# A change to a kernel

A Trainium2 kernel in raw Bass. Each change is traced through the code before it is run; then its result is given, and at the end why.

## The inputs

The reference program's inputs, by name, type and shape:

~~~text
x: float32 [8, 512, 256]
ctx_1024: float32 [8, 64, 256]
mask_BxS2_bf1: bool [8, 64]
mask_Bx1x1xS2_ff1: float32 [8, 1, 1, 64]
mask_SxS2_ik1: int32 [512, 64]
g_xattn: float32 [4]
g_ffn: float32 [4]
L0_xattn_Wq: float32 [256, 256]
L0_xattn_bq: float32 [256]
L0_xattn_Wkv: float32 [256, 512]
L0_xattn_bkv: float32 [512]
L0_xattn_Wo: float32 [256, 256]
L0_xattn_bo: float32 [256]
L0_ffn_gamma_light: float32 [256]
L0_ffn_wq_light: float32 [256, 512]
L0_ffn_wkv_light: float32 [256, 1024]
L0_ffn_wo_light: float32 [512, 256]
L0_ffn_q_routing_token: float32 [256]
L0_ffn_kv_routing_token: float32 [256]
L0_ffn_gamma_heavy: float32 [256]
L0_ffn_wq_heavy: float32 [256, 512]
L0_ffn_wkv_heavy: float32 [1024, 256]
L0_ffn_wo_heavy: float32 [512, 256]
L1_xattn_Wq: float32 [256, 256]
L1_xattn_bq: float32 [256]
L1_xattn_Wk: float32 [256, 256]
L1_xattn_bk: float32 [256]
L1_xattn_Wv: float32 [256, 256]
L1_xattn_bv: float32 [256]
L1_xattn_Wo: float32 [256, 256]
L1_xattn_bo: float32 [256]
L1_ffn_ln_gamma: float32 [256]
L1_ffn_ln_beta: float32 [256]
L1_ffn_fc1_q: int32 [256, 1024]
L1_ffn_fc1_scales: float32 [2, 1024]
L1_ffn_fc1_bias: float32 [1024]
L1_ffn_fc2_q: int32 [1024, 256]
L1_ffn_fc2_scales: float32 [8, 256]
L1_ffn_fc2_bias: float32 [256]
L2_xattn_Wq: float32 [256, 256]
L2_xattn_bq: float32 [256]
L2_xattn_Wk: float32 [256, 256]
L2_xattn_bk: float32 [256]
L2_xattn_Wv: float32 [256, 256]
L2_xattn_bv: float32 [256]
L2_ffn_wf: float32 [256, 256]
L2_ffn_uf: float32 [256, 256]
L2_ffn_bf: float32 [256]
L2_ffn_wi: float32 [256, 256]
L2_ffn_ui: float32 [256, 256]
L2_ffn_bi: float32 [256]
L2_ffn_wc: float32 [256, 256]
L2_ffn_uc: float32 [256, 256]
L2_ffn_bc: float32 [256]
L2_ffn_wo: float32 [256, 256]
L2_ffn_uo: float32 [256, 256]
L2_ffn_bo: float32 [256]
L2_ffn_in_c: float32 [256]
L3_xattn_w_q: float32 [256, 256]
L3_xattn_b_q: float32 [256]
L3_xattn_w_k: float32 [256, 256]
L3_xattn_b_k: float32 [256]
L3_xattn_w_v: float32 [256, 256]
L3_xattn_b_v: float32 [256]
L3_xattn_w_o: float32 [256, 256]
L3_xattn_b_o: float32 [256]
L3_ffn_gate_w: float32 [8, 256]
L3_ffn_rms_w: float32 [256]
L3_ffn_W1: float32 [8, 704, 256]
L3_ffn_W2: float32 [8, 704, 256]
L3_ffn_W3: float32 [8, 256, 704]
~~~

## The kernel

This version passes the check below. Parts that the changes do not touch are left out, as marked.

~~~python
from contextlib import ExitStack
from math import exp
import concourse.bass as bass
from concourse import mybir
import numpy as np
F32 = mybir.dt.float32
BF16 = mybir.dt.bfloat16
I32 = mybir.dt.int32
U8 = mybir.dt.uint8
ALU = mybir.AluOpType
ACT = mybir.ActivationFunctionType
AX_X = mybir.AxisListType.X
P = 128
B, S, D = 8, 512, 256
TB = S // P
NT = B * TB
KD = D // P
SC = 64
NH, HD = 16, 16
HH = NH // KD
NP = HH // 2
G = 4
GR = P // G
VW = HD + 1
LN_EPS = 1e-5
STAGES = ["L0_xattn", "L0_ffn", "L1_xattn", "L1_ffn", "L2_xattn", "L2_ffn", "L3_xattn", "L3_ffn"]
NE, DE = 8, 704
KE = -(-DE // P)
FULL = DE // P
WIDE = 2 * DE
# ... lines 31 to 46 stand in the diff
    out["swap"] = swap
    inv = (f(1.0) / np.power(f(10000.0), np.arange(0, HD, 2, dtype=f) / f(HD))).astype(f)
    for name, n in (("q", S), ("k", SC)):
        pos = (f(10.0) * (np.arange(n, dtype=f) / f(n))).astype(f)
        ang = (inv[(p % HD) // 2][:, None] * pos[None, :]).astype(f)
# ... lines 52 to 57 left out
    out["before"] = (q[:, None] < q[None, :]).astype(f)
    out["ones"] = np.ones((P, P), f)
    out["batch_slot"] = np.broadcast_to((q[:NT] // TB * 256).astype(f)[None, :], (P, NT)).copy()
    out["token"] = (np.arange(TB)[None, :] * P + p[:, None]).astype(f)
    out["region"] = np.broadcast_to((np.arange(NE) * (B * S + P)).astype(f)[None, :], (P, NE)).copy()
# ... lines 63 to 69 stand in the diff
        if name in OF_A_STAGE:
            continue
# ... lines 72 to 87 left out
    def take(self, *shape):
        n = 1
        for s in shape:
            n *= s
        ap = self.tensor[:, self.at:self.at + n]
        self.at += n
        assert self.at <= self.end, (self.at, self.end)
        if len(shape) == 2:
            ap = ap.rearrange("p (a b) -> p a b", b=shape[1])
        elif len(shape) == 3:
            ap = ap.rearrange("p (a b c) -> p a b c", b=shape[1], c=shape[2])
        elif len(shape) == 4:
            ap = ap.rearrange("p (a b c d) -> p a b c d", b=shape[1], c=shape[2], d=shape[3])
        return ap
class Order:
    def __init__(self, eng, sem):
        self.eng, self.sem, self.base, self.k, self.i, self.per = eng, sem, 0, 0, None, 0
    def mark(self, ins):
        ins.then_inc(self.sem, 1)
        self.k += 1
# ... lines 108 to 112 left out
    def settle(self, back=0):
        v = self.base + self.k - back
        self.eng.wait_ge(self.sem, v if self.i is None else self.i * self.per + v)
class Names:
    pass
def flamingo_kernel(nc, T, out, stages):
    ctx = ExitStack()
    with ctx:
# ... lines 121 to 131 left out
            def take(name):
                if len(taken) < len(held):
                    num = held[len(taken)].num
                    nc.release_semaphore(held[len(taken)])
                    held[len(taken)] = nc.alloc_semaphore(name=name, num=num)
                else:
                    held.append(nc.alloc_semaphore(name=name))
                taken.append(held[len(taken)].num)
                numbers[k % 2] = taken
                return held[len(taken) - 1]
# ... lines 142 to 148 left out
        mem = sb("mem", [P, 2 * W_N + A_N])
# ... lines 150 to 156 left out
        PS = ctx.enter_context(nc.psum_tensor("PS", [P, 8, 512], F32))
        def const(name, rows=P):
            at, n = CONST_AT[name]
            return consts[0:rows, at:at + n]
        ident = const("ident")
# ... lines 162 to 168 left out
        x_updated = sem("x_updated")
# ... lines 170 to 172 left out
        dve_order = sem("dve_order")
        act_order = sem("act_order")
        pool_order = sem("pool_order")
        loaded = [sem(f"{name}_weights_loaded") for name in stages]
        plans = []
        for k, name in enumerate(stages):
# ... lines 179 to 181 left out
            if plans:
                plans[-1].next = s
# ... lines 184 to 186 left out
            s.mem = mem
# ... lines 188 to 193 stand in the diff
            s.keys_loaded = sem(f"{name}_keys_loaded") if name.endswith("xattn") and name != "L2_xattn" else None
# ... lines 195 to 205 left out
        def dve_layernorm(dve, order, s, i, last_read=None):
# ... lines 207 to 218 left out
            for t in range(TB):
                dve.tensor_scalar(xn[:, t, :], x_all[:, i * TB + t, :], mean_var[:, t, 0:1], rstd[:, t:t + 1],
                                  ALU.subtract, ALU.mult).then_inc(s.ln_ready, 1)
# ... lines 222 to 230 left out
        def ln_apply(dve, s, i):
            dve.wait_ge(s.rstd_ready, i + 1)
            dve.wait_ge(s.xnT_psum, KD * i)
            for t in range(TB):
                dve.tensor_scalar(xn[:, t, :], x_all[:, i * TB + t, :], mean_var[:, t, 0:1], rstd[:, t:t + 1],
                                  ALU.subtract, ALU.mult).then_inc(s.ln_ready, 1)
        LN_MARKS = 2 * TB
        def stage_start(eng, s):
            if s.entered:
                return
            if not s.handed:
                eng.wait_ge(x_updated, s.x_before)
# ... lines 243 to 247 left out
            if s.k > 0 and plans[s.k - 1].looks_ahead:
                eng.wait_ge(plans[s.k - 1].xnT_ready, KD * (B + 1))
# ... lines 250 to 252 left out
        def pe_transpose_xn(pe, s, i, banks=(0, 1), src=None, ready=None):
            src = xn if src is None else src
# ... lines 255 to 260 left out
        def act_copy_xnT(act, s, i, banks=(0, 1), dst=xnT):
            for k in range(KD):
                act.wait_ge(s.xnT_psum, KD * i + k + 1)
                nc.scalar.activation(dst[:, k, :], PS[:, banks[k], :], ACT.Copy).then_inc(s.xnT_ready, 1)
        env = Names()
        env.LN_MARKS, env.PS, env.act_copy_xnT, env.const = LN_MARKS, PS, act_copy_xnT, const
        env.ctx2T, env.dve_layernorm, env.ident, env.mean_var = ctx2T, dve_layernorm, ident, mean_var
# ... lines 268 to 270 left out
        env.x_updated, env.xn, env.xnT, env.zeros_ready = x_updated, xn, xnT, zeros_ready
        env.x_loaded = x_loaded
        env.pool_order, env.ln_stats, env.ln_variance, env.ln_apply = pool_order, ln_stats, ln_variance, ln_apply
# ... lines 274 to 281 left out
        def _(sp):
            for k, s in enumerate(plans):
                if k > 0:
                    sp.wait_ge(x_updated, NT * k)
# ... lines 286 to 289 left out
                if k == 0:
                    for dst, src in s.first_loads:
                        sp.dma_start(dst, src).then_inc(s.keys_loaded, 16)
                    load_x(sp, 0)
                    for dst, src in s.loads:
                        sp.dma_start(dst, src).then_inc(s.weights_loaded, 16)
                    for b in range(1, B):
                        load_x(sp, b)
# ... lines 298 to 304 stand in the diff
                if s.name == "L1_ffn":
# ... lines 306 to 308 left out
                if s.sync_program:
# ... lines 310 to 325 left out
        def _(act):
# ... lines 327 to 330 left out
            act.dma_start(tg[:, 0:4], T["g_xattn"].rearrange("(a n) -> a n", a=1).broadcast_to([P, 4])).then_inc(gates_loaded, 16)
            act.dma_start(tg[:, 4:8], T["g_ffn"].rearrange("(a n) -> a n", a=1).broadcast_to([P, 4])).then_inc(gates_loaded, 16)
            act.wait_ge(gates_loaded, 32)
            nc.scalar.activation(tg[:], tg[:], ACT.Tanh).then_inc(gates_ready, 1)
            for k in range(KD):
                act.wait_ge(ctx_psum, k + 1)
                src = PS[:, k, :].rearrange("p (b s) -> p b s", s=SC)
                for e in range(2):
                    nc.scalar.activation(ctx2T[:, k, :, e * SC:(e + 1) * SC], src, ACT.Copy).then_inc(ctx_ready, 1)
# ... lines 340 to 367 left out
def plan_xattn(s, T, sem, small):
    L = s.name[:2]
    s.rope, s.masked = L == "L0", L in ("L0", "L1")
# ... lines 371 to 377 stand in the diff
    s.first_loads += [weight(s.wk, "wk"), (s.bk, n["bk"]), (s.of_head, T["table_of_head8" if s.rope else "table_of_head4"])]
    if s.rope:
        s.rotary = {n: take(w) for n, w in zip(ROTARY, (S, S, SC, SC))}
        s.first_loads += [(s.rotary[n], T["table_" + n]) for n in ("cos_k", "sin_k")]
    if s.masked:
# ... lines 383 to 386 left out
        s.first_loads.append((s.mask_u8 if s.rope else s.mask, mask.rearrange("a b s -> a (b s)").broadcast_to([P, B * SC])))
        s.first_loads.append((s.mask_of_key_u8 if s.rope else s.mask_of_key, T["mask_of_key_L0" if s.rope else "mask_of_key_L1"]))
    s.loads += [weight(s.wq, "wq"), (s.bq, n["bq"])]
# ... lines 390 to 400 stand in the diff
    s.gbo = take(D)
# ... lines 402 to 408 stand in the diff
    if s.masked:
# ... lines 410 to 413 left out
    if s.rope:
        s.raw, s.rot2 = take(KD, S), take(KD, S)
    s.handed = s.previous if L != "L0" else None
    s.stats_in_turn = {0: (2,), 1: (3, 4), 2: (5, 6, 7)} if L == "L3" else {0: (2, 3, 4), 1: (5, 6), 2: (7,)}
    s.of_turn = tuple(reversed(range(B))) if L == "L1" else tuple(range(B))
# ... lines 419 to 431 stand in the diff
def wait_for(eng, sem, value):
    if not (isinstance(value, int) and value <= 0):
        eng.wait_ge(sem, value)
def all_turns(eng, turn, order=None, marks=0):
# ... lines 436 to 444 left out
    turn(B, 0, ahead=False, drain=True)
BANK_O, BANK_DEN, BANK_M = 4, 5, 6
def routing_bank(b):
# ... lines 448 to 453 stand in the diff
    for f in range(KD):
# ... lines 455 to 489 left out
    def scores(b, f):
        if f == 0:
            pe.wait_ge(s.sems["q_roped"] if s.rope else s.sems["q_ready"], b + 1 if s.rope else KD * (b + 1))
        if b <= 1:
            wait_for(pe, s.sems["max_ready"], 2 * b + f)
        wait_for(pe, s.sems["exp_ready"], 2 * (b - 1) + f)
        qT = s.qT[:, b % 3, f, :]
        if s.masked:
            for g in range(G):
                row = s.mask_row[g * GR:g * GR + 1, :].rearrange("a (o b s) -> a o b s", o=1, s=SC)[:, :, s.of_turn[b]:s.of_turn[b] + 1, :]
                nc.tensor.matmul(PS[:, g, :], s.ones_row[g * GR:g * GR + 1, :],
                                 row.rearrange("a o b s -> a (o b) s").broadcast_to([1, HH, SC]), start=True, stop=False)
        for t in range(TB):
            for g in range(G):
                r = slice(g * GR, (g + 1) * GR)
                out = PS[:, g, :].rearrange("p (h t k) -> p h t k", h=2, t=TB)[:, :, t, :]
                last = nc.tensor.matmul(out, qT[r, t * P:(t + 1) * P], s.kbd[r, s.of_turn[b], f, :].rearrange("p (h k) -> p h k", h=2),
# ... lines 507 to 520 stand in the diff
        pe.wait_ge(s.sems["max_ready"], after)
        for g in range(G):
            r = slice(g * GR, (g + 1) * GR)
# ... lines 524 to 536 stand in the diff
                                    start=True, stop=True)
        last.then_inc(s.sems["pv_psum"], 1)
    def denominators(b, f):
        wait_for(pe, s.sems["recip_ready"], KD * b + f)
        if s.front:
# ... lines 542 to 549 stand in the diff
        for f in range(KD):
            last = nc.tensor.matmul(PS[:, BANK_M + 1 - t // 2, (t % 2) * D:(t % 2 + 1) * D], s.o[:, b % 2, f, t * P:(t + 1) * P],
                                    s.wo[:, f, :], start=f == 0, stop=f == KD - 1)
        if t % 2 == 1:
            last.then_inc(s.sems["y_psum"], 1)
# ... lines 555 to 573 left out
    def ranks(b):
        pe.wait_ge(m.sems["picked"], b + 1)
        if b + 3 < B:
            pe.wait_ge(s.sems["maxT_ready"], b + 4)
        pe.wait_ge(s.sems["recip_ready"], min(KD * (b + 2) + 1, KD * B))
        wait_for(pe, m.sems["ranks_ready"], b)
        out = PS[:, BANK_DEN, 0:(TB + 1) * NE]
        nc.tensor.matmul(out, e.const("before"), m.picked[:, TB * NE:(2 * TB + 1) * NE], start=True, stop=False)
# ... lines 582 to 585 left out
    pe.wait_ge(s.weights_loaded, 16 * len(s.loads))
# ... lines 587 to 591 left out
    for n in range(B + 1 if s.front else s.turns):
        now, before, old, route, place = turn_of(s, n)
# ... lines 594 to 601 left out
        if n == B + 1 and s.next.name == "L1_ffn":
            pe.wait_ge(e.sems_cleared, s.next.k - 1)
            ffn1_front_pe(pe, e, s.next, 0)
        if n + 1 < B:
# ... lines 606 to 609 left out
            if not s.front:
                wait_for(pe, s.sems["maxT_ready"], n)
            wait_for(pe, e.x_updated, s.x_before + TB * (n - 2) if n > 2 else 0)
# ... lines 613 to 630 left out
        def banks_free():
# ... lines 632 to 636 left out
            else:
                wait_for(pe, e.x_updated, s.x_before + TB * min(n - 2, B) if n > 2 else 0)
        if not s.rope:
            banks_free()
# ... lines 641 to 661 stand in the diff
            if route:
                pe.wait_ge(m.sems["lr_ready"], n - 2)
            project_out(n - 2, 2)
            project_out(n - 2, 3)
        if route:
            ranks(n - 3)
    if s.front:
        values(B - 1, 1)
        denominators(B - 1, 1)
        pe.wait_ge(e.x_updated, s.x_before + TB * (B - 1))
# ... lines 672 to 681 left out
EARLY_UNITS = B - 1
def plan_units(s, T, sem, small):
# ... lines 684 to 693 left out
    u.sems = {n: sem(f"{s.name}_unit_{n}") for n in ("summed", "mean", "squared", "scaled", "ready", "product", "dot", "dots")}
    u.stored = [sem(f"{s.name}_unit_stored{h}") for h in range(2)]
# ... lines 696 to 702 stand in the diff
            sp.dma_start(e.xn[:], u.rows[0]).then_inc(s.next.parts[0].sems["loaded"], 16)
# ... lines 704 to 711 left out
def sum_of_products(act, e, u, b):
    for t in range(TB):
        act.wait_ge(u.sems["product"], b + 1)
        tile = u.unit[:, b % 2, t, :]
        e.nc.scalar.activation(tile, tile, ACT.Copy, accum_out=u.raw[:, b * TB + t:b * TB + t + 1]).then_inc(u.sems["dot"], 1)
# ... lines 717 to 725 left out
def xattn_act(act, order, e, s):
    PS, nc = e.PS, e.nc
    handed = s.handed if s.front else None
# ... lines 729 to 734 left out
    def copy_xnT(b, k):
        act.wait_ge(s.xnT_psum, KD * b + k + 1)
        wait_for(act, s.sems["q_psum"], KD * b)
        nc.scalar.activation(e.xnT[:, k, :], PS[:, BANK_M + k, :], ACT.Copy).then_inc(s.xnT_ready, 1)
    def query(b, f):
# ... lines 740 to 743 left out
        nc.scalar.activation(s.raw[:, f, :] if s.rope else s.qT[:, b % 3, f, :], PS[:, BANK_M + f, :], ACT.Identity,
                             bias=s.bq[:, f:f + 1]).then_inc(s.sems["q_ready"], 1)
    def exponentials(b, f):
# ... lines 747 to 755 stand in the diff
    def copy_yT(b):
# ... lines 757 to 763 left out
    def copy_lr(b):
        act.wait_ge(m.sems["lr_psum"], b + 1)
        wait_for(act, m.sems["picked"], b - 1)
        nc.scalar.activation(m.logits[:, b % 2, :], PS[:, logits_bank(b), 0:TB * NE], ACT.Copy).then_inc(m.sems["lr_ready"], 1)
    def copy_ranks(b):
        act.wait_ge(m.sems["ranks_psum"], b + 1)
        wait_for(act, m.sems["slots"], b - 1)
        nc.scalar.activation(m.ranks[:, b % 2, :], PS[:, BANK_DEN, 0:(TB + 1) * NE], ACT.Copy).then_inc(m.sems["ranks_ready"], 1)
# ... lines 772 to 797 left out
    def unit_sums(b):
        act.wait_ge(e.x_updated, s.x_before + TB * (b + 1))
# ... lines 800 to 819 left out
    act.wait_ge(s.weights_loaded, 16 * len(s.loads))
# ... lines 821 to 826 left out
            tail_tanh(act, e, handed, b)
# ... lines 828 to 840 stand in the diff
            for f in range(KD):
                query(n + 1, f)
        if u and 0 <= n - 3 < EARLY_UNITS:
            unit_sums(n - 3)
        if u and 0 <= n - 4:
            unit_rows(act, e, u, n - 4)
# ... lines 847 to 857 stand in the diff
        if u and 0 <= n - 4 < EARLY_UNITS - 2:
# ... lines 859 to 861 left out
        if route:
            ratios(n - 3)
# ... lines 864 to 869 stand in the diff
        copy_lr(B - 2)
# ... lines 871 to 878 left out
def xattn_dve(dve, order, e, s):
    PS = e.PS
    handed = s.handed if s.front else None
    def stats(b):
        if s.k == 0:
            dve.wait_ge(e.x_loaded[min(b, 2)], 16 * (B - 2) if b >= 2 else 16)
        if handed:
            dve.wait_ge(e.x_updated, s.x_before - NT + TB * (b + 1))
# ... lines 887 to 894 left out
    def apply(b):
        dve.wait_ge(s.rstd_ready, b + 1)
        wait_for(dve, s.xnT_psum, KD * b)
        for t in range(TB):
            n = b * TB + t
            dve.tensor_scalar(e.xn[:, t, :], e.x_all[:, s.of_turn[b] * TB + t, :], s.mean_var[:, n, 0:1], s.rstd[:, n:n + 1],
                              ALU.subtract, ALU.mult).then_inc(s.ln_ready, 1)
# ... lines 902 to 941 left out
    def place_values(p):
        dve.wait_ge(s.sems["v_psum"], p + 1)
        dve.wait_ge(s.sems["zeroed"], 2)
        src = PS[:, BANK_O + p % 2, :].rearrange("p (b j e d) -> p b j e d", b=2, e=2, d=HD)
        dst = s.vbd[:, 2 * p:2 * p + 2, :].rearrange("p b (j e d) -> p b j e d", e=2, d=HD)
# ... lines 947 to 951 left out
    def rotate(b):
# ... lines 953 to 956 left out
        for f in range(KD):
            dve.wait_ge(s.sems["swap_psum"], KD * (b + 1) + f + 1)
            dve.tensor_tensor(s.rot2[:, f, :], PS[:, BANK_M + f, :], s.rotary["sin_q"], ALU.mult).then_inc(s.sems["swap_read"], 1)
        order.settle()
        dve.wait_ge(s.sems["swap_read"], KD * (b + 1))
        dve.tensor_tensor(rot, rot, s.rot2, ALU.add).then_inc(s.sems["q_roped"], 1)
# ... lines 963 to 976 stand in the diff
            dve.wait_ge(s.sems["y_psum"], 2 * b + t // 2 + 1)
            tile = e.x_all[:, s.of_turn[b] * TB + t, :]
            dve.scalar_tensor_tensor(tile, PS[:, BANK_M + 1 - t // 2, (t % 2) * D:(t % 2 + 1) * D], s.gate, tile, ALU.mult, ALU.add)\
                .then_inc(e.x_updated, 1)
# ... lines 981 to 1006 left out
    def shares(b):
# ... lines 1008 to 1011 left out
        dve.reciprocal(m.share[:, b % 2, :], m.share[:, b % 2, :]).then_inc(m.sems["share_ready"], 1)
    def pick_experts(b):
# ... lines 1014 to 1021 left out
        dve.tensor_tensor(m.diff[:, b % 2, :], m.top[:, :, 1], m.top[:, :, 0], ALU.subtract).then_inc(m.sems["diff_ready"], 1)
# ... lines 1023 to 1038 left out
    def norm_stats(b):
        dve.wait_ge(e.x_updated, s.x_before + TB * (b + 1))
# ... lines 1041 to 1064 left out
    dve.wait_ge(s.weights_loaded, 16 * len(s.loads))
# ... lines 1066 to 1069 left out
    dve.tensor_scalar(s.gbo, s.bo, s.gate, None, ALU.mult).then_inc(s.sems["setup"], 1)
    dve.wait_ge(s.sems["zeroed"], 2)
# ... lines 1072 to 1075 left out
    for n in range(B + 1 if s.front else s.turns):
        now, before, old, route, place = turn_of(s, n)
# ... lines 1078 to 1085 left out
        if handed and n == 0:
            for b in range(4, 6):
# ... lines 1088 to 1101 stand in the diff
            ffn1_weights(dve, order, e, early, n - 4)
        if n == 0:
# ... lines 1104 to 1108 left out
        if s.handed and not handed and n == 1:
            add_back(dve, e, s.handed, B - 1)
            dve.wait_ge(s.handed.sems["merged"], TB * B)
            dve.sem_inc(e.x_updated, NT)
        if s.rope and n + 1 < B:
            rotate(n + 1)
        if early and n == B - 1:
            ffn1_first_norm(dve, order, e, early, 0)
# ... lines 1117 to 1123 stand in the diff
            apply(n + 2)
        if route:
            pick_experts(n - 3)
        if old:
            add_out(n - 2)
# ... lines 1129 to 1134 stand in the diff
        add_out(B - 1)
        norm_stats(B - 1)
# ... lines 1137 to 1143 left out
def xattn_pool(pool, order, e, s):
# ... lines 1145 to 1153 left out
            order.settle()
            nc.gpsimd.tensor_scalar(m.xn_shift[:, c], m.xn_shift[:, c], -1.0, None, ALU.mult).then_inc(m.sems["xn_shift"], 1)
# ... lines 1156 to 1162 stand in the diff
        for b in range(2, 5):
# ... lines 1164 to 1171 left out
    def add_bias(b):
        pool.wait_ge(s.ln_ready, TB * (b + 1))
        tiles = e.x_all[:, s.of_turn[b] * TB:(s.of_turn[b] + 1) * TB, :]
        nc.gpsimd.tensor_tensor(tiles, tiles, s.gbo.rearrange("p (o d) -> p o d", o=1).broadcast_to([P, TB, D]),
                                ALU.add).then_inc(s.sems["biased"], 1)
# ... lines 1177 to 1220 left out
    def fold_gamma(w):
        c = s.next
        pool.wait_ge(c.weights_loaded, 16 * len(c.loads))
        for k in range(KD):
            g = c.gamma[w][:, k:k + 1]
            for matrix, times in ((c.wk, D ** 0.5), (c.wv, D ** 0.5), (c.wq, D ** 0.5 * CD ** -0.5)):
                nc.gpsimd.tensor_scalar(matrix[w][:, k, :], matrix[w][:, k, :], g, times, ALU.mult, ALU.mult)\
                    .then_inc(c.sems["setup"], 1)
    if u:
        add_bias(0)
# ... lines 1231 to 1242 stand in the diff
                product(pool, e, u, n - 4)
            if n == B:
                dots(pool, e, u, n - 4)
            if 0 <= n - 3 < EARLY_UNITS and n != B + 1:
# ... lines 1247 to 1261 left out
    for n in range(B + 1 if s.front else s.turns):
        now, before, old, route, place = turn_of(s, n)
# ... lines 1264 to 1271 left out
        if place:
            if now:
                pool.wait_ge(s.sems["scores"], 2 * n + 2)
            scatter(n - 4, 0, 3)
            if before:
                pool.wait_ge(s.sems["shifted_psum"], 2 * n)
# ... lines 1278 to 1290 left out
    take = s.w.take
# ... lines 1292 to 1300 left out
    take = s.a.take
# ... lines 1302 to 1306 left out
    s.sems = {n: sem(f"{s.name}_{n}") for n in (
        "setup", "var2_ready", "rstd2_ready", "hn_ready", "up_psum", "y_ready", "down_psum", "residual", "added")}
    s.handed = s.previous
    s.pe, s.act, s.dve, s.pool = ffn1_pe, ffn1_act, ffn1_dve, ffn1_pool
def ffn1_front_pe(pe, e, s, i):
    e.pe_transpose_xn(pe, s, i, src=s.hn, ready=s.sems["hn_ready"])
def ffn1_pe(pe, e, s):
    PS, nc = e.PS, e.nc
# ... lines 1315 to 1368 left out
    PS, nc = e.PS, e.nc
# ... lines 1370 to 1437 left out
    PS = e.PS
# ... lines 1439 to 1502 left out
    take = s.w.take
# ... lines 1504 to 1512 left out
    take = s.a.take
# ... lines 1514 to 1522 left out
    s.maxes, s.sums, s.scale = take(TB), take(TB), take(TB)
    s.probsT = take(TB, P)
    s.handed = s.previous
    s.sems = {n: sem(f"{s.name}_{n}") for n in (
        "k_psum", "k_ready", "qk_psum", "qk_ready", "v_psum", "v_ready", "scores", "shifted_ready",
        "exp_ready", "pT_psum", "pT_ready", "out_psum")}
# ... lines 1529 to 1546 left out
        last = e.nc.tensor.matmul(e.PS[:, 4 + f % 2, :], lhsT, s.kT[:, k, :], start=k == 0, stop=k == KD - 1)
# ... lines 1548 to 1560 left out
    e.pe_transpose_xn(pe, s, j, src=s.rows)
# ... lines 1562 to 1572 left out
    last.then_inc(s.sems["scores"], 1)
def xattn2_turn_probs(pe, e, s, j):
    pe.wait_ge(s.sems["exp_ready"], j + 1)
    wait_for(pe, s.sems["pT_ready"], j)
    for t in range(TB):
        last = e.nc.tensor.transpose(e.PS[0:SC, X2_BANK_PT, t * P:(t + 1) * P], s.probs[:, t, :], e.ident)
# ... lines 1579 to 1582 left out
        last = e.nc.tensor.matmul(e.PS[:, bank + t // 2, t % 2 * D:(t % 2 + 1) * D], s.probsT[0:SC, t, :], s.v[0:SC, OF_SLOT[j], :],
                                  start=True, stop=True)
# ... lines 1585 to 1597 left out
    wait_for(act, s.sems["scores"], j)
    e.act_copy_xnT(act, s, j, dst=s.rowsT)
# ... lines 1600 to 1602 left out
    e.nc.scalar.activation(s.probs, s.sc, ACT.Exp).then_inc(s.sems["exp_ready"], 1)
# ... lines 1604 to 1644 left out
    dve.wait_ge(s.sems["scores"], j + 1)
# ... lines 1646 to 1657 left out
    dve.wait_ge(s.sems["exp_ready"], j + 1)
# ... lines 1659 to 1727 left out
    take = s.w.take
    s.wx = [take(KD, D) for _ in GATES]
    s.wc = [take(KD, D) for _ in GATES]
    s.wo, s.uo = take(KD, D), take(KD, D)
    s.w.at = s.previous.previous.w.at
    s.bg = take(3, KD)
    s.bo, s.c0 = take(D), take(KD)
# ... lines 1735 to 1741 left out
    take = s.a.take
# ... lines 1743 to 1746 left out
    s.last = take(TB, D)
    s.var_ready, s.rstd_ready, s.ln_ready, s.xnT_psum, s.xnT_ready = (
        s.own_sem(f"{s.name}_own_{n}") for n in ("var_ready", "rstd_ready", "ln_ready", "xnT_psum", "xnT_ready"))
    s.sems = {n: s.own_sem(f"{s.name}_{n}") for n in (
        "gate_psum", "gate_ready", "c_ready", "own_psum", "own_ready", "last_psum", "last_ready", "sum_ready", "pool_sum", "tanh_ready")}
# ... lines 1752 to 1769 left out
        last = e.nc.tensor.matmul(e.PS[:, t // 2, (t % 2) * D:(t % 2 + 1) * D], e.xnT[:, k, t * P:(t + 1) * P],
                                  s.wo[:, k, :], start=k == 0, stop=k == KD - 1)
    last.then_inc(s.sems["own_psum"], 1)
def ffn2_pe(pe, e, s):
    PS, nc = e.PS, e.nc
# ... lines 1775 to 1819 left out
        last = e.PS[:, 2:4, :].rearrange("p b (t d) -> p (b t) d", d=D)
# ... lines 1821 to 1867 left out
SLOT_ROWS = NE * RE + NE * P
# ... lines 1869 to 1871 left out
    m.T = T
# ... lines 1873 to 1886 left out
    m.pos, m.next, m.ahead = c.take(TB * NE), c.take(NE), c.take(NE)
    m.none, m.region_end = c.take(NE), c.take(NE)
    m.diff, m.ratio, m.share = c.take(2, TB), c.take(2, TB), c.take(2, TB)
    m.weight = c.take(TB)
# ... lines 1891 to 1894 left out
    m.sems = {n: sem(f"{s.name}_{n}") for n in (
        "norm_var", "norm_rstd", "norm_ready", "y_ready", "residual", "yT_psum", "yT_ready", "lr_psum", "lr_ready",
        "xn_shift", "diff_ready", "ratio_ready", "share_ready", "picked", "ranks_psum", "ranks_ready", "slots", "meta_ready")}
# ... lines 1898 to 1911 left out
def plan_moe(s, T, sem, small):
    s.stores = True
    s.T = T
    s.front = f = s.previous.front
# ... lines 1916 to 1918 left out
    s.expert_loads = [(s.experts[:, (e + 2) % NE, :], T["L3_ffn_experts"][e]) for e in range(NE)]
    s.loads = s.expert_loads[:2]
# ... lines 1921 to 1930 left out
    s.weight, s.part, s.token = c.take(4), c.take(4), c.take(4).bitcast(mybir.dt.uint32)
    s.sems = {n: sem(f"{s.name}_{n}") for n in (
        "tiles_ready", "weights_ready", "rowT_psum", "rowT_ready", "up_psum", "gate_psum", "silu_ready", "meta_part", "meta_ready",
        "h_ready", "y_psum", "y_copied")}
    s.row_loaded_s = [sem(f"{s.name}_row_loaded{n}") for n in range(4)]
    s.expert_loaded_s = [s.own_sem(f"{s.name}_expert_loaded{n}") for n in range(2, NE)]
    s.experts_here, s.added_s = [s.own_sem(f"{s.name}_{n}") for n in ("experts_here", "added")]
    s.early_sync_program, s.sync_program = moe_early_sync, moe_sync
# ... lines 1939 to 1946 left out
    m.row = [s.mem[:, 0:ROW_N]] + [xn[:, k * ROW_N:(k + 1) * ROW_N] for k in range(3)]
# ... lines 1948 to 1952 left out
    return e.x_all[:, NT:NT + TB, :].rearrange("p t d -> p (t d)").rearrange("p (k n) -> p k n", k=KD)
# ... lines 1954 to 1960 stand in the diff
        sp.dma_start(*s.expert_loads[x]).then_inc(s.expert_loaded_s[x - 2], 16)
# ... lines 1962 to 1964 left out
    sp.wait_ge(s.weights_loaded, 32)
    sp.sem_inc(s.experts_here, 1)
    for x in range(2, NE):
        if x == NE - 1:
            sp.wait_ge(s.row_loaded_s[2], 16)
            sp.dma_start(*s.expert_loads[7]).then_inc(s.expert_loaded_s[5], 16)
        sp.wait_ge(s.expert_loaded_s[x - 2], 16)
        sp.sem_inc(s.experts_here, 1)
def all_scattered(eng, f, batches):
    for k in range(Y_BUFS):
        eng.wait_ge(f.scattered_s[k], 16 * 2 * TB * len(range(k, batches, Y_BUFS)))
# ... lines 1976 to 1979 left out
    PS, nc = e.PS, e.nc
# ... lines 1981 to 2015 left out
        last.then_inc(s.sems["y_psum"], 1)
# ... lines 2017 to 2026 left out
def moe_act(act, order, e, s):
    PS, nc = e.PS, e.nc
    m = moe_buffers(e, s)
    f = s.front
    def load(j):
# ... lines 2032 to 2038 left out
        row = act.value_load(s.tile_row[0:1, j:j + 1], min_val=0, max_val=SLOT_ROWS - P)
# ... lines 2040 to 2052 left out
        wait_for(act, s.sems["y_psum"], j - 1)
# ... lines 2054 to 2060 left out
        act.wait_ge(s.sems["y_psum"], j + 1)
# ... lines 2062 to 2078 left out
def moe_dve(dve, order, e, s):
    PS = e.PS
# ... lines 2081 to 2139 left out
    def weigh(j):
        row, r = m.row[j % 4], slice(j % 4, j % 4 + 1)
# ... lines 2142 to 2167 left out
NQ = 256
# ... lines 2169 to 2172 left out
NR = B * NQ
def plan_colt(s, T, sem, small):
    s.T = T
    take = s.w.take
    s.wq, s.wk, s.wv, s.wo, s.gamma = [], [], [], [], []
    for part in ("light", "heavy"):
# ... lines 2179 to 2188 left out
    take = s.a.take
    s.kT, s.qT, s.v = take(2, S), take(2, S), take(3, TB, P)
    s.probs, s.probsT = take(2, 2, S), take(2, 2, S)
# ... lines 2192 to 2198 left out
    s.earlier = s.a.take(TB, S)
    s.hoT = s.earlier.rearrange("p t j -> p (t j)").rearrange("p (i m n) -> p i m n", i=2, m=CT)
    s.loads.append((s.earlier, T["table_earlier"].rearrange("p (t j) -> p t j", t=TB)))
    s.row_scores = s.mem[:, W_N - NT * P:W_N]
    s.forth = s.back, s.mem[:, W_N - NT * P - TB * D:W_N - NT * P].rearrange("p (t d) -> p t d", d=D)
    s.units = u = s.previous.units
# ... lines 2205 to 2213 left out
    s.maxes, s.total, s.recip = c.take(2, CH), c.take(2, CH), c.take(2, CH)
    s.sems = {n: sem(f"{s.name}_{n}") for n in (
        "setup", "sumsq_ready", "rnorm_ready", "unit_ready", "dots_ready", "cd_psum",
        "shifted", "cd_exp", "cd_final", "cd_log", "cd_u", "score_row", "score_psum", "score_ready", "score_stored",
        "scores_spread", "slots_ready",
        "forth_loaded0", "forth_loaded1", "zero_rows", "results_stored", "light_x", "merged")}
# ... lines 2220 to 2222 left out
    for part in ("light", "heavy"):
# ... lines 2224 to 2250 left out
def colt_sync(sp, e, s):
    units = s.T["unit_rows"].rearrange("(b t p) d -> b p t d", p=P, t=TB)
# ... lines 2253 to 2327 left out
def colt_pe(pe, e, s):
# ... lines 2329 to 2331 left out
    def place(p, j):
# ... lines 2333 to 2517 left out
def colt_act(act, order, e, s):
    PS, nc = e.PS, e.nc
    light, heavy = s.parts
    def place(p, j):
# ... lines 2522 to 2629 left out
def colt_dve(dve, order, e, s):
# ... lines 2631 to 2636 left out
    def place(p, j):
# ... lines 2638 to 2681 left out
    def rank_tile(t):
        row = s.row_scores[:, t // TB * S:(t // TB + 1) * S]
# ... lines 2684 to 2812 left out
def colt_pool(pool, order, e, s):
# ... lines 2814 to 2832 left out
    for j in range(LIGHT_STEPS):
        pool.wait_ge(light.sems["recip_ready"], j + 1)
        for h in range(2):
            probs = s.probs[:, j % 2, h, :].rearrange("p (t k) -> p t k", k=P)
            recip = s.recip[:, j % 2, TB * h:TB * (h + 1)].rearrange("p (t o) -> p t o", o=1).broadcast_to([P, TB, P])
# ... lines 2838 to 2854 left out
def lay_out(i):
# ... lines 2856 to 2912 left out
    t["trash_rows"][:, D] = (B * S + np.arange(RE) % P).astype(np.int32).view(np.float32)
    t["L2_ffn_in_c"] = cols(i["L2_ffn_in_c"])
    return t
def declare_and_write(nc, tensors, stages):
    arrays = {f"in_{n}": np.ascontiguousarray(a) for n, a in tensors.items()}
# ... lines 2918 to 2924 stand in the diff
def kernel(**inputs):
# ... lines 2926 to 2930 left out
~~~

## The check

Each version is built for the chip and then run in the instruction-level simulator with its race detector on. The run must end, and the outputs must be finite and agree with the reference within bounds. A version can fail by a data race, a semaphore race, a deadlock, NaN or inf, wrong values, a read of memory that it has not written, or a refusal by the build. The simulator fills memory that was never written with NaN and refuses most reads of bytes that still belong to an earlier tile.

## Change 1, to the kernel above

~~~diff
--- before.py
+++ after.py
@@ -31,16 +31,24 @@
 MOE_TILES = 2 * B * S // P + NE - 1
 E_N = 2 * KD * DE + KE * D
 MOE_N = 3400
+PARTS = 3
+def bf16_pairs(a):
+    bits = (np.ascontiguousarray(a, np.float32).view(np.uint32) >> 16).astype(np.uint16)
+    return bits.view(np.float32)
 def shape_constants():
     p = np.arange(P)
     f = np.float32
-    out = {"ident": np.eye(P, dtype=f)}
+    out = {"ident": np.eye(P, dtype=f), "ident_bf": bf16_pairs(np.eye(P))}
     row = p % GR
     half = np.arange(2)
     for name, scale in (("of_head8", 64 ** -0.5), ("of_head4", 0.25)):
         out[name] = ((row[:, None] // HD) == half[None, :]).astype(f) * f(scale)
-    out["minus_max"] = np.concatenate([-(row[:, None] == (2 * k + p // SC)[None, :]).astype(f) for k in range(KD)], 1)
+    of_part = (row < 4 * PARTS)[:, None] & (row[:, None] % 4 == (np.arange(KD)[:, None] * 2 + (p // SC)[None, :]).reshape(1, -1))
+    out["minus_max"] = bf16_pairs(-of_part.astype(f))
     out["sums"] = ((p // SC)[:, None] == (np.arange(GR) // HD)[None, :]).astype(f)
+    place = np.arange(GR) % HD
+    of_tile = (place[None, :] == np.arange(TB)[:, None]) | ((place >= TB)[None, :] & (np.arange(TB) == 0)[:, None])
+    out["sums_of_tile"] = (out["sums"][:, None, :] * of_tile[None, :, :]).astype(f).reshape(P, TB * GR)
     swap = np.zeros((P, P), f)
     swap[p[0::2] + 1, p[0::2]] = -1.0
     swap[p[0::2], p[0::2] + 1] = 1.0
@@ -63,7 +71,7 @@
     out["slot_start"] = np.broadcast_to(P * np.arange(MOE_TILES, dtype=f)[None, :], (P, MOE_TILES)).copy()
     return out
 ROTARY = ("cos_q", "sin_q", "cos_k", "sin_k")
-OF_A_STAGE = ROTARY + ("earlier", "of_head8", "of_head4", "minus_max", "sums")
+OF_A_STAGE = ROTARY + ("earlier", "of_head8", "of_head4", "minus_max", "sums", "sums_of_tile")
 def constant_columns():
     at, cols = 0, {}
     for name, a in shape_constants().items():
@@ -188,6 +196,7 @@
             s.x_before = NT * k
             s.weights_loaded = loaded[k]
             s.looks_ahead = s.stores = False
+            s.act_loads = name in ("L1_xattn", "L3_xattn")
             s.handed = s.front = s.entered = None
             s.early_sync_program = s.sync_program = None
             s.first_loads, s.loads = [], []
@@ -298,7 +307,7 @@
                 for later in plans[k + 1:k + 2]:
                     for dst, src in later.first_loads:
                         sp.dma_start(dst, src).then_inc(later.keys_loaded, 16)
-                    for dst, src in later.loads:
+                    for dst, src in later.loads if not s.act_loads else ():
                         sp.dma_start(dst, src).then_inc(later.weights_loaded, 16)
                     if later.early_sync_program:
                         later.early_sync_program(sp, env, later)
@@ -371,7 +380,9 @@
     take = s.w.take
     s.wq, s.wk, s.wv, s.wo = take(KD, D), take(KD, D), take(KD, D), take(KD, D)
     s.bq, s.bk, s.bv, s.bo = take(KD), take(KD), take(D), take(D)
-    s.of_head, s.minus_max, s.sums = take(2), take(KD, P), take(GR)
+    s.of_head, s.sums, s.sums_of_tile = take(2), take(GR), take(TB, GR)
+    minus_max = take(KD * P // 2)
+    s.minus_max = minus_max.bitcast(BF16).rearrange("p (f n) -> p f n", f=KD)
     n = {c: T[f"{s.name}_{c}"] for c in ("wq", "wk", "wv", "wo", "bq", "bk")}
     def weight(w, c):
         return w, n[c].rearrange("p (k n) -> p k n", k=KD)
@@ -390,11 +401,16 @@
     if s.rope:
         s.loads += [(s.rotary[n], T["table_" + n]) for n in ("cos_q", "sin_q")]
     s.loads += [weight(s.wv, "wv"), (s.bv, T[f"{s.name}_bv"].broadcast_to([P, D])),
-                (s.minus_max, T["table_minus_max"].rearrange("p (f n) -> p f n", f=KD)),
-                (s.sums, T["table_sums"]), weight(s.wo, "wo"), (s.bo, T[f"{s.name}_bo"].broadcast_to([P, D]))]
+                (minus_max, T["table_minus_max"]),
+                (s.sums, T["table_sums"]),
+                (s.sums_of_tile.rearrange("p t n -> p (t n)"), T["table_sums_of_tile"]), weight(s.wo, "wo"), (s.bo, T[f"{s.name}_bo"].broadcast_to([P, D]))]
     s.kT = take(KD, B * SC)
     s.vbd = take(B, D)
-    s.max, s.maxT = take(S), take(S)
+    s.max = take(G, 2 * KD * TB)
+    s.max_rest = take(G, 2 * KD * TB)
+    s.max_parts = take(S // 2).bitcast(BF16)
+    s.maxT = take(S).bitcast(BF16).rearrange("p (b n) -> p b n", b=2)
+    s.split_on_pool, s.max_first = False, False
     take = s.a.take
     s.kbd = take(B, KD, P)
     s.qT = take(3, KD, S)
@@ -402,7 +418,7 @@
     s.mean_var, s.var_eps, s.rstd = take(NT, 2), take(NT), take(NT)
     s.probsT = take(KD, 4, S)
     s.o = take(2, KD, S)
-    s.recip = take(S)
+    s.recip, s.recip_few = take(S), s.w.take(P)
     s.recip_end = s.a.at
     if L == "L1":
         s.a.at = s.previous.back_end
@@ -419,13 +435,13 @@
     s.k_bank = 2 if L == "L1" else 0
     s.sems = {n: sem(f"{s.name}_{n}") for n in (
         "k_psum", "k_ready", "v_psum", "v_ready", "keys", "zeroed", "setup", "q_psum", "q_ready", "swap_psum", "swap_read", "q_roped",
-        "scores", "max_ready", "maxT_psum", "maxT_ready", "shifted_psum", "exp_ready", "pv_psum",
-        "den_psum", "recip_ready", "o_ready", "y_psum", "biased")}
+        "scores", "max_ready", "max_split", "maxT_psum", "maxT_ready", "shifted_psum", "exp_ready", "pv_psum",
+        "o_copied", "den_psum", "recip_ready", "recip_stored", "recip_spread", "o_ready", "y_psum", "biased")}
     s.front = plan_routing(s, T, sem, small) if L == "L3" else None
     s.turns = B + 4 if s.front else B + 2
     s.units = plan_units(s, T, sem, small) if L == "L0" else None
-    if s.units:
-        s.sync_program = units_sync
+    s.recips = T["recips"]
+    s.sync_program = units_sync if s.units else recips_sync
     s.pe, s.act, s.dve, s.pool = xattn_pe, xattn_act, xattn_dve, xattn_pool
 def turn_of(s, n):
     return n < B, 0 <= n - 1 < B, 0 <= n - 2 < B, s.front and 0 <= n - 3 < B, s.front and 0 <= n - 4 < B
@@ -448,6 +464,31 @@
     return 0 if b >= B - 2 else BANK_M
 def logits_bank(b):
     return 2 if b >= B - 2 else BANK_M
+def max_part(s, part):
+    n = 2 * KD * TB
+    return s.max_parts.rearrange("p (g n) -> p g n", g=G)[:, :, part * n:(part + 1) * n]
+def split_max(eng, order, s, b):
+    eng.wait_ge(s.sems["max_ready"], 2 * (b + 1))
+    order.mark(eng.tensor_copy(max_part(s, 0), s.max))
+    order.settle()
+    order.mark(eng.tensor_tensor(s.max_rest, s.max, max_part(s, 0), ALU.subtract))
+    order.settle()
+    order.mark(eng.tensor_copy(max_part(s, 1), s.max_rest))
+    order.settle()
+    eng.tensor_tensor(max_part(s, 2), s.max_rest, max_part(s, 1), ALU.subtract).then_inc(s.sems["max_split"], 1)
+def spread_recips(sp, s, b, f):
+    k = KD * b + f
+    few = s.recips[f].rearrange("(q r) n -> q r n", r=HD)[:, 0:TB, :].rearrange("q t n -> q (t n)").rearrange("q (o n) -> q o n", o=1)
+    sp.wait_ge(s.sems["recip_ready"], k + 1)
+    sp.dma_start(s.recips[f], s.recip_few).then_inc(s.sems["recip_stored"], 16)
+    sp.wait_ge(s.sems["recip_stored"], 16 * (k + 1))
+    wait_for(sp, s.sems["o_ready"], k)
+    sp.dma_start(s.recip, few.broadcast_to([NH // KD, HD, S])).then_inc(s.sems["recip_spread"], 16)
+def recips_sync(sp, e, s):
+    for b in range(B):
+        for f in range(KD):
+            if (b, f) != (B - 1, KD - 1):
+                spread_recips(sp, s, b, f)
 def xattn_pe(pe, e, s):
     PS, nc = e.PS, e.nc
     pe.wait_ge(s.keys_loaded, 16 * len(s.first_loads))
@@ -507,14 +548,15 @@
                                         start=not s.masked, stop=not s.masked or t == TB - 1)
         last.then_inc(s.sems["scores"], 1)
     def turn_max(b):
-        pe.wait_ge(s.sems["max_ready"], 2 * (b + 1))
+        pe.wait_ge(s.sems["max_split"], b + 1)
         if s.front and b == 0:
             pe.wait_ge(s.sems["v_ready"], B)
         if s.front:
             wait_for(pe, s.sems["recip_ready"], KD * (b - 1) + 1)
-        columns = s.max.rearrange("p (c t) -> p t c", t=TB)
+        columns = s.max_parts.rearrange("p (c t) -> p t c", t=TB)
         for t in range(TB):
-            last = nc.tensor.transpose(PS[:, BANK_DEN if s.front else BANK_M, t * P:(t + 1) * P], columns[:, t, :], e.ident)
+            last = nc.tensor.transpose(PS[:, BANK_DEN if s.front else BANK_M, t * P // 2:(t + 1) * P // 2].bitcast(BF16), columns[:, t, :],
+                                       e.const("ident_bf").bitcast(BF16))
         last.then_inc(s.sems["maxT_psum"], 1)
     def scores_of_keys(b, f, after):
         pe.wait_ge(s.sems["maxT_ready"], b + 1)
@@ -524,13 +566,13 @@
             nc.tensor.matmul(PS[:, g, :], s.kbd[r, s.of_turn[b], f, :], s.qT[r, b % 3, f, :], start=True, stop=False)
         for g in range(G):
             r = slice(g * GR, (g + 1) * GR)
-            last = nc.tensor.matmul(PS[:, g, :], s.minus_max[r, f, :], s.maxT[r, :], start=False, stop=True)
+            last = nc.tensor.matmul(PS[:, g, :], s.minus_max[r, f, :], s.maxT[r, b % 2, :], start=False, stop=True)
         last.then_inc(s.sems["shifted_psum"], 1)
     def values(b, f):
         if b == 0 and f == 0:
             pe.wait_ge(s.sems["v_ready"], B)
         pe.wait_ge(s.sems["exp_ready"], 2 * b + f + 1)
-        wait_for(pe, s.sems["o_ready"], KD * b + f)
+        wait_for(pe, s.sems["o_copied"], KD * b + f)
         for c in range(G):
             at = (G * f + c) * GR
             last = nc.tensor.matmul(PS[c * GR:(c + 1) * GR, BANK_O, :], s.vbd[:, s.of_turn[b], at:at + GR], s.probsT[:, f, c, :],
@@ -542,8 +584,14 @@
             pe.wait_ge(s.sems["maxT_ready"], min(b + 1 + f, B))
             if f == 1:
                 wait_for(pe, m.sems["ranks_ready"], b - 1)
-        for c in range(G):
-            last = nc.tensor.matmul(PS[c * GR:(c + 1) * GR, BANK_DEN, :], s.sums, s.probsT[:, f, c, :], start=True, stop=True)
+        if (b, f) == (B - 1, KD - 1):
+            for c in range(G):
+                last = nc.tensor.matmul(PS[c * GR:(c + 1) * GR, BANK_DEN, :], s.sums, s.probsT[:, f, c, :], start=True, stop=True)
+        else:
+            for t in range(TB):
+                for c in range(G):
+                    last = nc.tensor.matmul(PS[c * GR:(c + 1) * GR, BANK_DEN, 0:P], s.sums_of_tile[:, t, :],
+                                            s.probsT[:, f, c, t * P:(t + 1) * P], start=t == 0, stop=t == TB - 1)
         last.then_inc(s.sems["den_psum"], 1)
     def project_out(b, t):
         pe.wait_ge(s.sems["o_ready"], KD * (b + 1))
@@ -641,21 +689,18 @@
             if route:
                 wait_for(pe, m.sems["lr_ready"], n - 3)
                 turn_y(n - 3)
-            if old and not s.front:
-                project_out(n - 2, 0)
+        if now and s.max_first:
+            turn_max(n)
         if before:
             scores_of_keys(n - 1, 1, min(2 * n + 2, 2 * B))
         if s.rope:
             banks_free()
         if route:
             logits(n - 3)
-        if old and s.front:
-            project_out(n - 2, 0)
-        if now:
+        if now and not s.max_first:
             turn_max(n)
         if old:
-            if s.rope:
-                project_out(n - 2, 0)
+            project_out(n - 2, 0)
             project_out(n - 2, 1)
             if now and not s.front:
                 pe.wait_ge(s.sems["maxT_ready"], n + 1)
@@ -696,7 +741,14 @@
     return u
 def units_sync(sp, e, s):
     u = s.units
-    for b in range(EARLY_UNITS):
+    for n in range(1, EARLY_UNITS + 4):
+        if 0 <= n - 2 < B - 1:
+            spread_recips(sp, s, n - 2, 1)
+        if n - 1 < B:
+            spread_recips(sp, s, n - 1, 0)
+        b = n - 4
+        if b < 0:
+            continue
         if b == 3:
             sp.wait_ge(s.xnT_psum, KD * B)
             sp.wait_ge(u.stored[0], 16)
@@ -747,9 +799,13 @@
         act.wait_ge(s.sems["shifted_psum"], 2 * b + f + 1)
         bias = dict(bias=s.bias_of_key[:, s.of_turn[b]:s.of_turn[b] + 1]) if s.masked else {}
         nc.scalar.activation(s.probsT[:, f, :, :], PS[:, 0:G, :], ACT.Exp, **bias).then_inc(s.sems["exp_ready"], 1)
+    def copy_o(b, f):
+        act.wait_ge(s.sems["pv_psum"], KD * b + f + 1)
+        wait_for(act, s.sems["y_psum"], 2 * (b - 1))
+        nc.scalar.activation(s.o[:, b % 2, f, :], PS[:, BANK_O, :], ACT.Copy).then_inc(s.sems["o_copied"], 1)
     def copy_max(b):
         act.wait_ge(s.sems["maxT_psum"], b + 1)
-        nc.scalar.activation(s.maxT, PS[:, BANK_DEN if s.front else BANK_M, :], ACT.Copy).then_inc(s.sems["maxT_ready"], 1)
+        nc.scalar.activation(s.maxT[:, b % 2, :], PS[:, BANK_DEN if s.front else BANK_M, 0:S // 2].bitcast(BF16), ACT.Copy).then_inc(s.sems["maxT_ready"], 1)
     m = s.front
     if m:
         yT = routing_yT(e)
@@ -828,13 +884,19 @@
     act.wait_ge(s.sems["keys"], 1)
     for n in range(B + 1 if s.front else s.turns):
         now, before, old, route, place = turn_of(s, n)
+        if old:
+            copy_o(n - 2, 1)
         if n + 1 < B:
             for k in range(KD):
                 copy_xnT(n + 1, k)
         if handed and n == 0:
             tail_tanh(act, e, handed, 7)
+        if s.act_loads and n == (1 if handed else 2):
+            act.wait_ge(e.x_updated, s.x_before)
+            for dst, src in s.next.loads:
+                act.dma_start(dst, src).then_inc(s.next.weights_loaded, 16)
         if handed and n == 1:
-            act.wait_ge(e.x_updated, s.x_before)
+            act.dma_start(*s.next.expert_loads[5]).then_inc(s.next.expert_loaded_s[3], 16)
         if before:
             exponentials(n - 1, 0)
         if n + 1 < B:
@@ -847,11 +909,14 @@
         if route:
             normalised(n - 3)
             copy_yT(n - 3)
+        if now and s.max_first:
+            copy_max(n)
         if before:
+            copy_o(n - 1, 0)
             exponentials(n - 1, 1)
         if route:
             copy_lr(n - 3)
-        if now:
+        if now and not s.max_first:
             copy_max(n)
         if u and 0 <= n - 3 < EARLY_UNITS:
             unit_squares(n - 3)
@@ -864,6 +929,7 @@
             copy_ranks(n - 3)
             residual(n - 3)
     if m:
+        copy_o(B - 1, 1)
         normalised(B - 2)
         copy_yT(B - 2)
         normalised(B - 1)
@@ -963,14 +1029,22 @@
     def maxima(b, f):
         dve.wait_ge(s.sems["scores"], 2 * b + f + 1)
         wait_for(dve, s.sems["maxT_psum"], b)
-        dve.tensor_reduce(s.max.rearrange("p (g n) -> p g n", g=G)[:, :, 8 * f:8 * f + 8],
+        dve.tensor_reduce(s.max[:, :, 8 * f:8 * f + 8],
                           PS[:, 0:G, :].rearrange("p g (a k) -> p g a k", k=SC), AX_X, ALU.max).then_inc(s.sems["max_ready"], 1)
+    def reciprocals(b, f):
+        dve.wait_ge(s.sems["den_psum"], KD * b + f + 1)
+        if (b, f) == (B - 1, KD - 1):
+            dve.reciprocal(s.recip, PS[:, BANK_DEN, :]).then_inc(s.sems["recip_ready"], 1)
+        else:
+            dve.reciprocal(s.recip_few, PS[:, BANK_DEN, 0:P]).then_inc(s.sems["recip_ready"], 1)
     def normalise(b, f):
-        dve.wait_ge(s.sems["den_psum"], KD * b + f + 1)
-        dve.reciprocal(s.recip, PS[:, BANK_DEN, :]).then_inc(s.sems["recip_ready"], 1)
-        dve.wait_ge(s.sems["pv_psum"], KD * b + f + 1)
-        dve.wait_ge(s.sems["recip_ready"], KD * b + f + 1)
-        dve.tensor_tensor(s.o[:, b % 2, f, :], PS[:, BANK_O, :], s.recip, ALU.mult).then_inc(s.sems["o_ready"], 1)
+        dve.wait_ge(s.sems["o_copied"], KD * b + f + 1)
+        if (b, f) == (B - 1, KD - 1):
+            dve.wait_ge(s.sems["recip_ready"], KD * b + f + 1)
+        else:
+            dve.wait_ge(s.sems["recip_spread"], 16 * (KD * b + f + 1))
+        o = s.o[:, b % 2, f, :]
+        dve.tensor_tensor(o, o, s.recip, ALU.mult).then_inc(s.sems["o_ready"], 1)
     def add_out(b):
         dve.wait_ge(s.sems["biased"], b + 1)
         for t in range(TB):
@@ -1088,14 +1162,24 @@
                 tail_add(dve, e, handed, b)
         if route:
             norm_stats(n - 3)
+        if old and n - 2 == B - 1:
+            normalise(n - 2, 0)
         if old:
-            normalise(n - 2, 1)
+            reciprocals(n - 2, 1)
+        if old and n - 2 < B - 1:
+            normalise(n - 2, 0)
         if route:
             norm_scales(n - 3)
         for b in s.stats_in_turn.get(n, ()):
             stats(b)
         if now:
             maxima(n, 1)
+            if not s.split_on_pool:
+                if n == 0:
+                    dve.wait_ge(s.sems["zeroed"], 1)
+                split_max(dve, order, s, n)
+        if old:
+            normalise(n - 2, 1)
         if early and n == 4:
             dve.wait_ge(e.sems_cleared, early.k - 1)
         if early and n in (4, 5):
@@ -1117,7 +1201,7 @@
         if early and n == B:
             ffn1_second_norm(dve, order, e, early, 0)
         if before:
-            normalise(n - 1, 0)
+            reciprocals(n - 1, 0)
         if early and n == B:
             ffn1_rows(dve, order, e, early, 0)
         if n + 2 < B and not m:
@@ -1129,6 +1213,8 @@
     if m:
         shares(B - 3)
         place_rows(B - 3)
+        normalise(B - 1, 0)
+        reciprocals(B - 1, 1)
         normalise(B - 1, 1)
         norm_stats(B - 2)
         norm_scales(B - 2)
@@ -1156,7 +1242,7 @@
     handed = s.handed if m else None
     if not handed:
         xn_scales(0)
-    nc.gpsimd.memset(s.max, 0.0).then_inc(s.sems["zeroed"], 1)
+    nc.gpsimd.memset(s.max_parts, 0.0).then_inc(s.sems["zeroed"], 1)
     nc.gpsimd.memset(s.vbd, 0.0).then_inc(s.sems["zeroed"], 1)
     if handed:
         xn_scales(0)
@@ -1231,12 +1317,16 @@
         for n in range(B + 2):
             for b in s.stats_in_turn.get(n, ()):
                 xn_scales(b)
-            if n < 2:
-                fold_gamma(n)
             if n + 1 < B:
                 add_bias(n + 1)
             if 0 <= n - 3 < EARLY_UNITS:
                 unit_mean(n - 3)
+            if n < B:
+                if n == 0:
+                    pool.wait_ge(s.sems["zeroed"], 1)
+                split_max(nc.gpsimd, order, s, n)
+            if n < 2:
+                fold_gamma(n)
             if n == B + 1:
                 unit_scales(n - 3)
             if 0 <= n - 4:
@@ -1954,7 +2044,6 @@
 def moe_early_sync(sp, e, s):
     for dst, src in s.small_loads:
         sp.dma_start(dst, src).then_inc(s.front.small_loaded, 16)
-    sp.dma_start(*s.expert_loads[5]).then_inc(s.expert_loaded_s[3], 16)
 def moe_sync(sp, e, s):
     e.stage_start(sp, s)
     for x in (2, 3, 4, 6):
@@ -2918,7 +3007,7 @@
     T = {n[3:]: nc.dram_tensor(n, a.shape, mybir.dt.from_np(a.dtype), kind="ExternalInput").ap() for n, a in arrays.items()}
     T["out"] = nc.dram_tensor("out_x", (B * S + P, D), F32, kind="ExternalOutput").ap()
     for n, shape in (("slots", (SLOT_ROWS, ROW_N)), ("unit_rows", (B * S, D)),
-                     ("row_scores", (B * S,)), ("routed_in", (2 * NR, D)), ("routed_out", (NR + P, D))):
+                     ("row_scores", (B * S,)), ("recips", (KD, P, P)), ("routed_in", (2 * NR, D)), ("routed_out", (NR + P, D))):
         T[n] = nc.dram_tensor(n, shape, F32, kind="Internal").ap()
     flamingo_kernel(nc, T, T["out"], stages)
     return arrays
~~~

### Trace

1. The diff, hunk by hunk.
 - Constants: `ident_bf`, `minus_max` as packed bf16, `sums_of_tile` [P, 4*32], `PARTS = 3`.
 - `OF_A_STAGE`: gains `sums_of_tile`.
 - `s.act_loads` for L1_xattn and L3_xattn; SP skips `later.loads` there.
 - `plan_xattn`: takes `sums_of_tile`, half-size `minus_max`, `max` [4,16], `max_rest`, `max_parts`, two-slot bf16 `maxT`, flags `split_on_pool, max_first = False, False`, `recip_few` [P,128].
 - Semaphores `max_split`, `o_copied`, `recip_stored`, `recip_spread`; DRAM `recips`; `recips_sync`.
 - New `max_part`, `split_max`, `spread_recips`.
 - PE: `turn_max` transposes bf16 parts, the shifted scores use bf16, `values` waits `o_copied`, `denominators` forms 128 columns, project_out moves.
 - `units_sync` interleaves `spread_recips`.
 - ACT: `copy_o`, bf16 `copy_max`, the next stage's weight loads, expert load 5.
 - DVE: `reciprocals` split from `normalise`, reordered; `split_max` if not `split_on_pool`.
 - Pool: memset of `max_parts`; in the loop of the units stage, `split_max` on Pool.
 - `moe_early_sync` loses expert load 5; `recips` is declared [2,128,128].

2. Is the three-part layout consistent? `max_part` views 512 bf16 as [4 groups, 128] and part p takes columns 16p to 16p+15. `"p (c t) -> p t c"` with t = 4 gives c = 32g + 4*part + 2f + h. `of_part` keeps rows with row % 32 < 12 and row % 4 equal to 2f + h. These match, so each group's matmul adds its three parts. The columns 48 to 127 of each group are zeroed by `memset(s.max_parts, 0.0)`, and both splitters wait on `zeroed`. The layout holds.

3. Do the transposes fit PSUM? Output t covers fp32 columns 64t to 64t+63, seen as 128 bf16, even count and aligned. The Trainium skill's PSUM page says a 2-byte transpose with unit step, even runs and 4-byte starts puts each element at its own address. ACT reads columns 0:256 as 512 bf16. Closed.

4. Are the short denominators right? For t = 0..3, quadrant c accumulates into columns 0:128 with `start=t == 0`. `sums_of_tile[:, t, :]` is nonzero at row place t of each head, and places 4 to 15 get tile 0, so no denominator is zero. Four quadrants are separate zero regions, as the PSUM page states, so interleaved groups do not clear one another. `spread_recips` takes rows 0:4 of each 16 and broadcasts 512 columns over 16 rows: 8*16 = 128 partitions. The shapes agree.

5. Who splits the maxima in L0_xattn? The only printed assignment is `s.split_on_pool, s.max_first = False, False`, with no dependence on L. DVE runs `if not s.split_on_pool:` and then `split_max(dve, order, s, n)` for every stage. The Pool hunk, in the loop that also does `fold_gamma` and `unit_mean` under `if u:`, has

 `if n < B:` ... `split_max(nc.gpsimd, order, s, n)`

 with no test of that flag. L0 has `s.units`, so both engines split there.

6. Run n = 0 of L0. DVE issues `maxima(0, 1)`, which takes `max_ready` to 2, waits `zeroed >= 1`, then `max_ready >= 2`, and copies `s.max` into `max_part(s, 0)`. Pool finishes `add_bias(1)`, waits `zeroed >= 1` and `max_ready >= 2`, and writes the same `max_part(s, 0)`. Both then write `max_rest`, part 1 and part 2. Does some wait order the two? `order.settle()` waits on each engine's own semaphore only. `add_bias(1)` waits on `ln_ready`, raised by an earlier `apply`, not by DVE's split. Nothing printed orders them: write against write on `max_parts` and `max_rest`.

7. What follows in that stage. Each batch adds 2 to `max_split`, one per engine, while `turn_max(b)` waits `b + 1`. At b = 0 either increment meets the value 1, so PE may transpose while the other engine is still writing. At b = 1 the value 2 may already be there from batch 0 alone. `maxima(1, 0)` then rewrites `s.max` after `maxT_psum >= 1`, and the slower splitter may still be reading it. The shared semaphore is also ambiguous, but its increments come at the end of sequences whose first writes already conflict.

8. Is `recip_few` safe against its store? DVE in turn n = b+1 runs `reciprocals(b, 0)`; SP waits `recip_ready >= 2b+1` and starts the store from `recip_few`. In turn b+2 DVE runs `reciprocals(b, 1)` first, and only afterwards `normalise(b, 0)`, whose wait on `recip_spread >= 16*(2b+1)` would imply the store finished.
 `reciprocals(b, 1)` itself waits only `den_psum >= 2b+2`. `denominators(b, 1)` waits `recip_ready >= 2b+1`, which says the reciprocal was made, not stored. No printed wait puts `recip_stored` before that write. So a DMA read of `recip_few` and DVE's overwrite are unordered, in every xattn stage that uses this path. For `reciprocals(b+1, 0)` the preceding `normalise(b, 1)` does wait the spread, so that half closes.

9. `s.recip` itself: SP waits `o_ready >= k` before the spread of k, and DVE waits `recip_spread` before use. The last pair (7,1) writes the whole of `recip` after `normalise(7, 0)` on DVE, which reads it; the order in the turn is `normalise(n-2, 0)` then `reciprocals`, and the front tail has the same order. Closed apart from DVE's own queue order.

10. `s.o`: `copy_o` on ACT waits `pv_psum` and `y_psum >= 2(b-1)`, that is both projections of batch b-2, before reusing slot b % 2. `values` waits `o_copied` before overwriting `BANK_O`. Closed.

11. Weight loads on ACT: in L1 at n = 2 and in L3 at n = 1, all `s.next.loads` increment `weights_loaded` 16 each, the same total as SP gave. The expert load 5 moves with its own semaphore. The counts are kept.

12. Forecast. Two unordered pairs stand. Step 6 is met first, in turn 0 of the first stage, on every schedule; step 8 follows from turn 2. The ambiguity of `max_split` in step 7 is real, but the conflicting writes precede it. A data race on `max_parts` or `max_rest` is expected.

Verdict before the run: it fails with a data race (chance of passing: 4 in 100).

### Result

The version failed with a data race.

~~~text
RaceCondition: Single-core race (core 0)
WRITE(mem) without proper synchronization with prior op WRITE(mem) which is DVE instruction #81, but this WRITE is only synchronized with DVE instructions through #80.
Prior Instruction I-7067 : DVE TensorCopy wait:S[L0_xattn_max_ready]>=2 out=[dt.bfloat16@mem_set+15452:[[71064, 128], [128, 4], [1, 16]]] in=[dt.float32@mem_set+7598:[[35532, 128], [1, 64]]]  update:S[dve_order]++1
Current Instruction I-559 :  PL TensorCopy wait:S[L0_xattn_max_ready]>=2 out=[dt.bfloat16@mem_set+15452:[[71064, 128], [128, 4], [1, 16]]] in=[dt.float32@mem_set+7598:[[35532, 128], [1, 64]]]  update:S[pool_order]++1
~~~

## Trying a fix

Step 6 found it: in L0_xattn, DVE `TensorCopy` I-7067 and Pool `TensorCopy` I-559, both released by `max_ready>=2`, write the same bf16 range. `split_on_pool` must name Pool there, the owner that the reordered loop prepares. Step 8's `recip_few` overwrite needs a `recip_stored` wait.

~~~diff
--- before.py
+++ after.py
@@ -411,5 +411,5 @@
     s.max_parts = take(S // 2).bitcast(BF16)
     s.maxT = take(S).bitcast(BF16).rearrange("p (b n) -> p b n", b=2)
-    s.split_on_pool, s.max_first = False, False
+    s.split_on_pool, s.max_first = L == "L0", False
     take = s.a.take
     s.kbd = take(B, KD, P)
@@ -1034,4 +1034,5 @@
     def reciprocals(b, f):
         dve.wait_ge(s.sems["den_psum"], KD * b + f + 1)
+        wait_for(dve, s.sems["recip_stored"], 16 * (KD * b + f))
         if (b, f) == (B - 1, KD - 1):
             dve.reciprocal(s.recip, PS[:, BANK_DEN, :]).then_inc(s.sems["recip_ready"], 1)
~~~

With the flag set only for L0, one engine splits in each stage and `max_split` rises once per batch. The new wait covers the earlier store; within `spread_recips` that store waits only on earlier reciprocals and normalisations, and no cycle is seen there. The largest count asked is 240, which fifteen stores supply. A later fault, perhaps in left-out lines or the moved loads, may still show, but passing is more likely. Chance of passing: 80 in 100.

The patched version failed with a data race.

~~~text
RaceCondition: Single-core race (core 0)
WRITE(mem) without proper synchronization with prior op READ(mem) which is DVE instruction #235, but this WRITE is only synchronized with DVE instructions through #230.
Prior Instruction I-7401 : DVE TensorTensor wait:S[L0_xattn_recip_spread]>=240 out=[dt.float32@mem_set+29056:[[35532, 128], [1, 512]]] in=[dt.float32@mem_set+29056:[[35532, 128], [1, 512]], dt.float32@mem_set+30080:[[35532, 128], [1, 512]]] op=AluOpType.mult  update:S[L0_xattn_o_ready]++1
Current Instruction I-7404 : DVE Reciprocal wait:S[L0_xattn_recip_stored]>=240 out=[dt.float32@mem_set+30080:[[35532, 128], [1, 512]]] in=[dt.float32@PS_set+2560:[[4096, 128], [1, 512]]]  update:S[L0_xattn_recip_ready]++1
~~~

### A second try, on top of the first

The first fault is gone: the run gets past both splitters to batch 7, where another race, which it hid, shows. Prior I-7401 is `normalise(7, 0)`: it waits `recip_spread>=240`, reads all 512 columns of `s.recip` at 30080 and raises `o_ready`. Current I-7404 is `reciprocals(7, 1)`, which writes those columns. Step 9 left this pair to DVE's queue order; the message shows the write synchronized only through DVE instruction 230, the read being 235. The reordered `normalise` and `reciprocals` calls, with the full-width last branch, set it off. `recip_stored>=240` concerns `recip_few` only. `normalise(7, 0)` is the fifteenth to raise `o_ready`, so the last branch must wait for `KD * B - 1`. The shared function mends L0, L1 and L3 alike.

~~~diff
--- before.py
+++ after.py
@@ -1036,4 +1036,5 @@
         wait_for(dve, s.sems["recip_stored"], 16 * (KD * b + f))
         if (b, f) == (B - 1, KD - 1):
+            dve.wait_ge(s.sems["o_ready"], KD * B - 1)
             dve.reciprocal(s.recip, PS[:, BANK_DEN, :]).then_inc(s.sems["recip_ready"], 1)
         else:
~~~

The wait makes the read of `s.recip` complete before the write. In both printed paths, the last ordinary turn and the front tail, `normalise(B - 1, 0)` stands ahead of the call, so fifteen increments can arrive and no cycle forms. The sixteenth follows the wait, so it cannot race with it. The remaining risk is a fault in L1 or L3, which the run has not reached, perhaps in the moved loads. Chance of passing: 80 in 100.

The patched version passed the check.

The run confirms both races cured; it was not run on a chip. Pool keeps L0's split. Its call still does not test `split_on_pool`, but it stands under `if u:`, and only L0, where the patch sets the flag, has units. No run tested the `recip_stored` wait alone; with it, SP's store of one pair ends before DVE's next reciprocal. The second try blames reordering. The diff's `wait_for(pe, s.sems["o_copied"], KD * b + f)` instead removed `values`' wait on `o_ready`.

## Why change 1 failed

The checker's rule, from the messages, is that a DVE or Pool write must be synchronized with a prior access to the same bytes, even one by the same engine, as on DVE here. Before the change DVE was the only printed writer of `s.max` after Pool's memset, and no engine split the maxima. The change added one split on DVE, under a flag that was False everywhere, and one on Pool in L0 that tests no flag.

The second race is a write after a read. Before the change `values(b, f)` waited for `o_ready`, and the front tail runs `values(B - 1, 1)` before `denominators(B - 1, 1)`, so `den_psum` carried the order; in L0 the same order of calls is likely, in left-out lines. With `o_copied` there, ACT's copy frees `BANK_O` and says nothing of DVE's multiplication. The new wait on `o_ready` states that order directly.

Harm on a chip is unclear for the first race. Both engines run the same `split_max`, but the doubled count also lets PE transpose unfinished or old maxima. A wrong maximum is one shift per query and head, shared by numerator and denominator, so it mostly cancels unless an exponent overflows or underflows. For the second race no run shows harm on a chip either: both instructions stand in DVE's own in-order queue.

The trace in hindsight. The forecast before the first run was right, and steps 5 and 6 decided it.

Step 7's doubled `max_split` is real but later, and giving the split to Pool alone in L0 ends it. Step 8's fault, `recip_few` rewritten before its store, was never shown by a run: its wait went in with the first patch, and its ordering through PE partly rests on left-out lines.

Step 9 falls short where it says "Closed apart from DVE's own queue order": the checker does not accept that order for the last write of `s.recip`. Step 10 looked at the change from `o_ready` to `o_copied` in `values` only for `BANK_O`, and missed that the old wait had also ordered `s.recip`.

To carry over. When work can be done by either of two engines under a flag, check that exactly one of them does it wherever it is needed, and that the completion semaphore rises per round by what its waits expect. When a buffer is stored by DMA, check that its next write is ordered after the store, not just after the value was made. When a wait is moved to another semaphore, check which other buffers the old wait ordered, including those that one engine both reads and rewrites.
